# A change to a kernel

A Trainium2 kernel in raw Bass. Each change is traced through the code before it is run; then its result is given, and at the end why.

## The inputs

From the reference program:

~~~python
kernel_name = 'mk_adj_preln_d2_adj_r2_c246d4'
~~~

The reference program's inputs, by name, type and shape:

~~~text
x: float32 [32, 256, 512]
adj: float32 [256, 256]
L0_gnn_W_lang: float32 [512, 512]
L0_gnn_W_grav: float32 [512, 512]
L0_gnn_W_V: float32 [512, 512]
L0_gnn_W_O: float32 [512, 512]
L0_gnn_gate_logit: float32 []
L0_gnn_log_sigma: float32 []
L1_gnn_bias: float32 [512]
~~~

## The kernel

This version passes the check below. Parts that the changes do not touch are left out, as marked.

~~~python
from contextlib import ExitStack
import concourse.bass as bass
from concourse import mybir
F32 = mybir.dt.float32
F32R = mybir.dt.float32r
ALU = mybir.AluOpType
ACT = mybir.ActivationFunctionType
P = 128
LN_EPS = 1e-5
EPS = 1e-8
def adjacency_block(nc, x, adj, w_lang_t, w_grav_t, w_v, w_o_t, gate_logit, log_sigma, bias, out):
    B, N, D = x.shape
    DC = D // P
    NC = N // P
    GP = 2
    C = GP * NC
    PAIRS = B // GP
    assert (D, N) == (512, 256) and PAIRS % 2 == 0 and PAIRS >= 4 and DC == C == 4
    x_pairs = x.rearrange("(p g) (k r) d -> p r (g k) d", g=GP, r=P)
    out_pairs = out.rearrange("(p g) (k r) d -> p r (g k) d", g=GP, r=P)
    with ExitStack() as ctx:
        def sb(name, shape, dt=F32):
            return ctx.enter_context(nc.sbuf_tensor(name, shape, dt))
        def hi_lo(name, shape):
            return [sb(name + "_hi", shape, F32R), sb(name + "_lo", shape, F32R)]
        def sem(name):
            return ctx.enter_context(nc.semaphore(name))
        ring = [ctx.enter_context(nc.psum_tensor(f"ring{j}", [P, 512], F32)) for j in range(3)]
        rows = ctx.enter_context(nc.psum_tensor("rows", [P, GP, N], F32))
        gram = [[ctx.enter_context(nc.psum_tensor(f"gram{b}{k}", [P, 2, N], F32)) for k in range(NC)] for b in range(GP)]
        flat = lambda bank: bank[:].rearrange("p k n -> p (k n)")
        k_turned = [gram[b][0] for b in range(GP)]
        L, G = 0, 1
        PLACES = [(name, j) for name in ("yl_lo", "yg_lo", "x1_ready", "v_lo") for j in range(4)]
        TURNS_AND_OUTPUTS = [("hT_lo", 0), ("hT_lo", 1), ("out_ready", 0), ("hT_lo", 2), ("out_ready", 1), ("hT_lo", 3),
                             ("out_ready", 2), ("out_ready", 3)]
        H_TURNED = {0: (gram[0][0], 0), 1: (gram[0][1], 0), 3: (gram[1][0], 1)}
        PLACES += [place for place in TURNS_AND_OUTPUTS if place[0] != "hT_lo" or place[1] not in H_TURNED]
        assert len(PLACES) % 3 == 0
        def place_of(name, j):
            return PLACES.index((name, j))
        ident = sb("ident", [P, P])
        ones = sb("ones", [P, P])
        ones_r = sb("ones_r", [P, P], F32R)
# ... lines 45 to 54 left out
        x1 = sb("x1", [P, C, D])
# ... lines 56 to 60 left out
        kl = [kernels[:, b].rearrange("p (k n) -> p k n", k=NC) for b in range(GP)]
        kg = [kernels[:, GP + b].rearrange("p (k n) -> p k n", k=NC) for b in range(GP)]
        q_sb = sb("q_sb", [P, C, 2 * N])
        kT = [hi_lo(f"kT{b}", [P, NC, N]) for b in range(GP)]
        h1s = hi_lo("h1s", [P, C, D])
        sq_b = sb("sq_b", [P, GP, N])
        unused = adj_raw[:].rearrange("p k n -> p (k n)").bitcast(mybir.dt.bfloat16).rearrange("p (a c n) -> p a c n", a=2, c=C)
        inexact = kT[0][0][:].rearrange("p k n -> p (k n)")
        most_inexact, is_inexact = sb("most_inexact", [1, 1]), sb("is_inexact", [1, 1], mybir.dt.int32)
        def col(name, n=C, dt=F32):
            return sb("c_" + name, [P, n], dt)
# ... lines 72 to 75 left out
        nrm2, nrm2c, rn, sq = col("nrm2"), col("nrm2c"), col("rn"), col("sq")
# ... lines 77 to 83 left out
        names = """wait_carrier ld_x_0 ld_x_1 ld_x_2 ld_x_3 x_moved ld_adj ld_small ld_l_0 ld_l_1 ld_l_2 ld_l_3
# ... lines 85 to 88 left out
            c_wv_hi c_wv_lo c_wo_hi c_wo_lo mm_wvo c_vo_hi c_vo_lo c_vo_half
            stat0 var0 rstd0 norm0 h_ready mm_t hT_hi hT_lo
            mm_yl yl_hi yl_lo mm_yg yg_hi yg_lo mm_v v_hi v_lo
            mm_q q_copied mm_s dg_l dg_g nrm_c rn_ready mm_bcl kl_mask kl_sum
            mm_bcg sqb y_lin y_dist kg_exp kg_sum
            col_l col_g kg_scaled k_ready mm_kt kT_hi kT_lo
            mm_o x1_ready stat1 var1 rstd1 norm1 h1_f h1_hi h1_lo x1_bias mm_l out_ready""".split()
        S = {n: sem(n) for n in names}
        KIND = "lg"
        def after(eng, name, per, p, n):
            value = per * p + n
            if isinstance(value, int) and value <= 0:
                return
            eng.wait_ge(S[name], value)
        def standing_alone(eng):
            eng.sem_inc(S["wait_carrier"], 1)
        f = lambda t: t.bitcast(F32)
        def pairs(eng, one_pair, last_pair):
            one_pair(0, 0, first=True)
            later_pairs(eng, one_pair, last_pair)
# ... lines 109 to 111 left out
                one_pair(2 * turn + 2, 0)
            last_pair()
        def ring_bank(name, j):
            if name == "hT_lo" and j in H_TURNED:
                return flat(H_TURNED[j][0])
            return ring[place_of(name, j) % 3][:]
        GRAMS = [flat(gram[b][k]) for b in range(GP) for k in range(NC)]
        turned_bank = [GRAMS, [ring[0][:], ring[1][:], ring[2][:], flat(rows)]]
        low_banks = [(ring[0][:], ring[1][:]), (ring[2][:], flat(rows))]
        def low_place(kind, j):
            if j == 3:
                return low_banks[kind][0][:, 0:3 * P]
            return low_banks[kind][1][:, (j - 1) * P:(2 * j - 1) * P]
        LAST = PAIRS - 1
        LAST_BANKS = {
            ("x1_ready", 0): (flat(gram[0][1]), ("y_lin", GP, LAST, 1)),
            ("x1_ready", 1): (flat(gram[1][1]), ("y_lin", GP, LAST, 2)),
            ("x1_ready", 2): (flat(gram[0][0]), ("kT_lo", GP, LAST, 1)),
            ("x1_ready", 3): (flat(gram[1][0]), ("kT_lo", GP, LAST, 2)),
            ("out_ready", 0): (flat(rows), ("kl_sum", C, LAST, C)),
            ("out_ready", 1): (ring_bank("out_ready", 1), ("out_ready", C, LAST, 2)),
            ("out_ready", 2): (flat(gram[0][1]), ("x1_ready", C, LAST, 1)),
            ("out_ready", 3): (flat(gram[1][1]), ("x1_ready", C, LAST, 2)),
        }
        def is_last(q):
            return isinstance(q, int) and q == LAST
        def result_bank(name, j, q):
            return LAST_BANKS[name, j][0] if is_last(q) else ring_bank(name, j)
        def x1_of(q):
            return x_in[LAST % 2] if is_last(q) else x1
# ... lines 142 to 149 left out
        def _(sp):
            def load(p, par, c):
                sp.dma_start(x_in[par][:, c, :], x_pairs[p][:, c, :]).then_inc(S[f"ld_x_{c}"], 16)
            by_rows = lambda w: w.rearrange("(c r) e -> r c e", r=P)
            for j in range(DC):
                e = slice(j * P, (j + 1) * P)
                sp.dma_start(raw[L][:, :, e], by_rows(w_lang_t)[:, :, e]).then_inc(S[f"ld_l_{j}"], 16)
            for j in range(DC):
                e = slice(j * P, (j + 1) * P)
                sp.dma_start(raw[G][:, :, e], by_rows(w_grav_t)[:, :, e]).then_inc(S[f"ld_g_{j}"], 16)
            for c in range(C):
                load(0, 0, c)
            sp.dma_start(raw_v[:], by_rows(w_v)).then_inc(S["ld_wv"], 16)
            sp.dma_start(raw_o[:], by_rows(w_o_t)).then_inc(S["ld_wo"], 16)
            sp.dma_start(adj_raw[:], by_rows(adj)).then_inc(S["ld_adj"], 16)
            sp.wait_ge(S["c_wv_lo"], 1)
            for c in range(C):
                load(1, 1, c)
            def store(q, c):
                after(sp, "out_ready", C, q + 1, c + 1)
                sp.dma_start(out_pairs[q][:, c, :], x1_of(q)[:, c, :]).then_inc(S[f"st_out_{c}"], 16)
            def one_pair(p, par, first=False):
                if not first:
                    for c in range(C):
                        after(sp, "x_moved", C, p - 1, c + 1)
                        load(p + 1, 1 - par, c)
                    for c in range(C):
                        store(p - 1, c)
            def last_pair():
                for q in (LAST - 1, LAST):
                    for c in range(C):
                        store(q, c)
            pairs(sp, one_pair, last_pair)
            for c in range(C):
                sp.wait_ge(S[f"st_out_{c}"], 16 + 16 * PAIRS)
        @block.tensor
        def _(pe):
            def product(dst, lhs, rhs, terms, then=None, passes=((0, 0), (0, 1), (1, 0))):
                for t in range(terms):
                    for a, b in passes:
                        mm = pe.matmul(dst, lhs(a, t), rhs(b, t), start=(t == 0 and (a, b) == passes[0]),
                                       stop=(t == terms - 1 and (a, b) == passes[-1]))
                if then is not None:
                    mm.then_inc(S[then], 1)
            def bank(reader, j, p, prior=None):
                place = place_of(reader, j)
                name, j = PLACES[(place - 3) % len(PLACES)]
                ahead = {"hT_lo": 1, "x1_ready": -1}.get(name, 0)
                if prior is not None:
                    after(pe, *prior)
                else:
                    after(pe, name, 4, p + ahead - (place < 3), j + 1)
                return ring[place % 3][:]
            def turn_weights(kind):
                for j in range(DC):
                    pe.wait_ge(S[f"ld_{KIND[kind]}_{j}"], 16)
                    for c in range(DC):
                        mm = pe.transpose(turned_bank[kind][j][:, c * P:(c + 1) * P], raw[kind][:, c, j * P:(j + 1) * P], ident[:])
                    mm.then_inc(S["mm_wt_" + KIND[kind]], 1)
            def form_rows(kind):
                pe.wait_ge(S[f"wn_{KIND[kind]}_lo"], DC)
# ... lines 211 to 215 left out
            def form_low(kind):
                pe.wait_ge(S[f"a_{KIND[kind]}_hi"], DC)
                for j in range(1, DC):
                    for i in range(j):
                        mm = pe.transpose(low_place(kind, j)[:, i * P:(i + 1) * P],
                                          f(a_form[kind][0][:, i, j * P:(j + 1) * P]), ident[:])
                    mm.then_inc(S["mm_low_" + KIND[kind]], 1)
            def turn_h_chunk(p, j):
                if j == 0:
                    after(pe, "h_ready", C, p + 1, C)
                if j in H_TURNED:
                    dst, b = flat(H_TURNED[j][0]), H_TURNED[j][1]
                    after(pe, "kl_mask", GP, p, b + 1)
                    after(pe, "y_lin", GP, p, b + 1)
                else:
                    dst = bank("hT_lo", j, p)
                for c in range(C):
                    mm = pe.transpose(dst[:, c * P:(c + 1) * P], h[:, c, j * P:(j + 1) * P], ident[:])
                mm.then_inc(S["mm_t"], 1)
            def project_y(p, kind, js=range(DC)):
                for j in js:
                    name = f"y{KIND[kind]}_lo"
                    dst = bank(name, j, p)
                    if kind == L and j == 0:
                        after(pe, "v_lo", C, p - 1, C)
                    if kind == L and j == 2:
                        after(pe, "hT_lo", DC, p, 3)
                    a_hi, a_lo = a_form[kind]
                    for t in range(DC):
                        if kind == L and j == 0:
                            after(pe, "hT_hi", DC, p, t + 1)
                        pe.matmul(dst, a_hi[:, t, j * P:(j + 1) * P], hT[0][:, t, :], start=(t == 0), stop=False)
                    for t in range(j + 1):
                        mm = pe.matmul(dst, a_lo[:, t, j * P:(j + 1) * P], hT[0][:, t, :], start=False, stop=(t == j))
                    mm.then_inc(S[f"mm_y{KIND[kind]}"], 1)
            def project_v(p, js, first):
                for j in js:
                    dst = bank("v_lo", j, p, ("c_vo_lo", 0, 0, DC) if first and j < 3 else None)
                    product(dst, lambda a, t: hT[a][:, t, j * P:(j + 1) * P], lambda b, t: w_vo[b][:, t, :], DC, "mm_v",
                            ((0, 0), (0, 1), (1, 2)))
            def gram_products(p, b):
                after(pe, "yl_lo", DC, p, DC)
                after(pe, "yg_lo", DC, p, DC)
                after(pe, "hT_lo", DC, p, DC)
                after(pe, "kT_lo", GP, p - 1, b + 1)
                at = slice(b * N, (b + 1) * N)
                for k in range(NC):
                    c = NC * b + k
                    product(gram[b][k][:], lambda a, t: hT[a][:, t, c * P:(c + 1) * P], lambda a, t: y[a][:, :, t, at], DC, "mm_q")
            def mirror(p, b):
                after(pe, "q_copied", C, p, NC * (b + 1))
                for k in range(NC):
                    for kind in (G, L):
                        for j in range(NC):
                            at = kind * N + k * P
                            mm = pe.matmul(gram[b][k][:, kind, j * P:(j + 1) * P], q_sb[:, NC * b + j, at:at + P], ident[:],
                                           is_transpose=True, start=False, stop=True, skip_group_check=True)
                mm.then_inc(S["mm_s"], 1)
            def spread(column, done):
                for c in range(C):
                    b, k = divmod(c, NC)
                    mm = pe.transpose(rows[:, b, k * P:(k + 1) * P], column[:, c:c + 1].to_broadcast([P, P]), ident[:])
                mm.then_inc(S[done], 1)
            def spread_squares(p, first=False):
                if first:
                    pe.wait_ge(S["c_inexact"], 2)
                after(pe, "kl_sum", C, p - 1, C)
                after(pe, "dg_g", C, p, C)
                spread(sq, "mm_bcg")
            def spread_norms(p):
                after(pe, "sqb", 1, p, 1)
                after(pe, "rn_ready", 1, p, 1)
                spread(rn, "mm_bcl")
            def turn_k(q, bs=range(GP)):
                for b in bs:
                    after(pe, "k_ready", GP, q, b + 1)
                    if not is_last(q):
                        after(pe, "hT_lo", DC, q + 1, 4 if b else 1)
                    for m in range(NC):
                        for k in range(NC):
                            mm = pe.transpose(k_turned[b][:, m, k * P:(k + 1) * P], kl[b][:, k, m * P:(m + 1) * P], ident[:])
                    mm.then_inc(S["mm_kt"], 1)
            def free_bank(name, j, p):
                if is_last(p) and (name, j) == ("out_ready", 3):
                    return bank(name, j, p, ("v_lo", C, p, 3))
                if not is_last(p - 1):
                    return bank(name, j, p)
                dst, read = LAST_BANKS[name, j]
                after(pe, *read)
                return dst
            def attend(p, js=range(C)):
                for j in js:
                    b, k = divmod(j, NC)
                    dst = free_bank("x1_ready", j, p)
                    after(pe, "kT_lo", GP, p - 1, b + 1)
                    after(pe, "v_lo", C, p - 1, NC * (b + 1))
                    product(dst, lambda a, t: kT[b][a][:, t, k * P:(k + 1) * P], lambda a, t: v[a][:, NC * b + t, :], NC, "mm_o")
            def convolve(p, j, passes):
                b, m = divmod(j, NC)
                dst = free_bank("out_ready", j, p)
                after(pe, "h1_lo", C, p - 1, NC * (b + 1))
                product(dst, lambda a, t: adj2[a][:, t, m * P:(m + 1) * P], lambda a, t: h1s[a][:, NC * b + t, :], NC, "mm_l", passes)
            def one_pair(p, par, first=False, passes=None):
                project_y(p, L)
                if first:
                    pe.wait_ge(S["c_inexact"], 1)
                    pe.matmul(flat(rows), ones_r[:], inexact, start=True, stop=True).then_inc(S["mm_inexact"], 1)
                    pe.wait_ge(S["a_g_lo"], DC)
                    pe.wait_ge(S["a_g_twice"], DC - 1)
                    project_y(p, G)
                    pe.wait_ge(S["c_wv_lo"], 1)
                    pe.wait_ge(S["c_wo_lo"], 1)
                    for j in range(DC):
                        dst = bank("x1_ready", j, p, ("c_vo_lo", 0, 0, 1) if j == 3 else None)
                        product(dst, lambda a, t: wv_s[a][:, t, j * P:(j + 1) * P], lambda b, t: wo_s[b][:, t, :], DC, "mm_wvo")
                else:
                    project_y(p, G, (0, 1, 2))
                    turn_k(p - 1)
                    project_y(p, G, (3,))
                    attend(p)
                gram_products(p, 0)
                gram_products(p, 1)
                mirror(p, 0)
                if first:
                    pe.wait_ge(S["c_vo_half"], DC)
                project_v(p, (0,), first)
                mirror(p, 1)
                project_v(p, (1,), first)
                spread_squares(p, first)
                project_v(p, (2,), first)
                spread_norms(p)
                project_v(p, (3,), first)
                for name, j in TURNS_AND_OUTPUTS:
                    if name == "hT_lo":
                        turn_h_chunk(p, j)
                    elif not first:
                        convolve(p, j, passes)
            def last_pair(passes):
                project_y(LAST, L)
                project_y(LAST, G, (0, 1, 2))
                turn_k(LAST - 1)
                project_y(LAST, G, (3,))
                attend(LAST, (0,))
                gram_products(LAST, 0)
                attend(LAST, (1,))
                gram_products(LAST, 1)
                mirror(LAST, 0)
                attend(LAST, (2,))
                mirror(LAST, 1)
                attend(LAST, (3,))
                project_v(LAST, (0,), False)
                spread_squares(LAST)
                project_v(LAST, (1,), False)
                spread_norms(LAST)
                project_v(LAST, (2, 3), False)
                turn_k(LAST)
                convolve(LAST, 0, passes)
                attend(PAIRS, (0, 1))
                convolve(LAST, 1, passes)
                attend(PAIRS, (2, 3))
                convolve(LAST, 2, passes)
                convolve(LAST, 3, passes)
                for j in range(C):
                    convolve(PAIRS, j, passes)
# ... lines 380 to 397 left out
            def later(passes):
                later_pairs(pe, lambda p, par: one_pair(p, par, passes=passes), lambda: last_pair(passes))
# ... lines 400 to 406 left out
        def _(act):
            def round_hi(dst, src, done):
                act.activation(dst, src, ACT.Copy).then_inc(S[done], 1)
            def split_hi(p, made, place, dst, done, js=range(4)):
                for j in js:
                    after(act, made, 4, p, j + 1)
                    round_hi(dst[:, j, :], ring_bank(place, j), done)
            def split_y(p, kind, js):
                n = KIND[kind]
                split_hi(p, f"mm_y{n}", f"y{n}_lo", y[0][:, kind], f"y{n}_hi", js)
            def halve(p, made, bank, js=range(DC)):
                for j in js:
                    after(act, made, DC, p, j + 1)
                    act.activation(hT[0][:, j, :], bank(j), ACT.Copy, scale=0.5).then_inc(S["hT_hi"], 1)
            def normalise_h(p, par):
                after(act, "norm0", 1, p, 1)
                after(act, "mm_t", DC, p - 1, DC)
                if not (isinstance(p, int) and p < 2):
                    after(act, "h1_lo", C, p - 2, C)
                for c in range(C):
                    act.activation(h[:, c, :], x_in[par][:, c, :], ACT.Relu, bias=nm0[:, c:c + 1],
                                   scale=rs0[:, c:c + 1]).then_inc(S["h_ready"], 1)
# ... lines 429 to 436 left out
                        act.activation(h[:, c, :], x1_of(q)[:, c, :], ACT.Relu, **h1).then_inc(S["h1_f"], 1)
            def copy_q(p, cs):
                for c in cs:
                    after(act, "mm_q", C, p, c + 1)
                    act.activation(q_sb[:, c, :], GRAMS[c], ACT.Copy).then_inc(S["q_copied"], 1)
            def copy_sq_rows(p):
                after(act, "mm_bcg", 1, p, 1)
                act.activation(sq_b[:], rows[:], ACT.Copy).then_inc(S["sqb"], 1)
            def clamp_distance(q, b):
                after(act, "y_lin", GP, q, b + 1)
                for k in range(NC):
                    c = NC * b + k
                    act.activation(kg[b][:, k, :], kg[b][:, k, :], ACT.Relu, bias=sq[:, c:c + 1]).then_inc(S["y_dist"], 1)
            def gauss(q, b):
                after(act, "y_dist", C, q, NC * (b + 1))
                act.activation(kg[b][:], kg[b][:], ACT.Exp, scale=scal[:, NEG_INV:NEG_INV + 1]).then_inc(S["kg_exp"], 1)
            def scale_g(q, b):
                after(act, "col_g", 3 * GP, q, 3 * (b + 1))
                for k in range(NC):
                    c = NC * b + k
                    act.activation(kg[b][:, k, :], kg[b][:, k, :], ACT.Copy, scale=fac_g[:, c:c + 1]).then_inc(S["kg_scaled"], 1)
            def kernel_hi(q, bs=range(GP)):
                for b in bs:
                    after(act, "mm_kt", GP, q, b + 1)
                    round_hi(kT[b][0][:], k_turned[b][:], "kT_hi")
            def turned_weights_hi(kind):
                for j in range(DC):
                    act.wait_ge(S["mm_wt_" + KIND[kind]], j + 1)
                    round_hi(wn[kind][0][:, j, :], turned_bank[kind][j], f"wn_{KIND[kind]}_hi")
            def form_hi(kind, rows_of_a):
                for i in rows_of_a:
                    act.wait_ge(S["mm_a_" + KIND[kind]], i + 1)
                    round_hi(a_form[kind][0][:, i, i * P:D], GRAMS[i][:, i * P:D], f"a_{KIND[kind]}_hi")
# ... lines 470 to 498 left out
            def kernel_and_y(p):
                q = p - 1
                split_y(p, L, (0, 1))
                scale_g(q, 0)
                split_y(p, L, (2,))
                scale_g(q, 1)
                split_y(p, L, (3,))
                split_y(p, G, (0, 1, 2))
                kernel_hi(q)
                split_y(p, G, (3,))
            def one_pair(p, par, first=False):
                if first:
                    first_pair()
                else:
                    kernel_and_y(p)
                    copy_q(p, (0,))
                    normalise_h1(p - 1)
                    copy_q(p, (1, 2, 3))
                normalise_h(p + 1, 1 - par)
                split_hi(p, "mm_v", "v_lo", v[0], "v_hi", (0, 1))
                copy_sq_rows(p)
                clamp_distance(p, 0)
                clamp_distance(p, 1)
                split_hi(p, "mm_v", "v_lo", v[0], "v_hi", (2,))
                gauss(p, 0)
                gauss(p, 1)
                split_hi(p, "mm_v", "v_lo", v[0], "v_hi", (3,))
                halve(p + 1, "mm_t", lambda j: ring_bank("hT_lo", j))
            def last_pair():
                kernel_and_y(LAST)
                copy_q(LAST, range(C))
                split_hi(LAST, "mm_v", "v_lo", v[0], "v_hi", (0,))
                copy_sq_rows(LAST)
                for b in range(GP):
                    clamp_distance(LAST, b)
                    gauss(LAST, b)
                split_hi(LAST, "mm_v", "v_lo", v[0], "v_hi", (1,))
                normalise_h1(LAST - 1, (0,))
                scale_g(LAST, 0)
                split_hi(LAST, "mm_v", "v_lo", v[0], "v_hi", (2,))
                scale_g(LAST, 1)
                normalise_h1(LAST - 1, (1,))
                split_hi(LAST, "mm_v", "v_lo", v[0], "v_hi", (3,))
                kernel_hi(LAST)
                normalise_h1(LAST - 1, (2, 3))
                for b in range(GP):
                    normalise_h1(LAST, (NC * b, NC * b + 1), half=b)
            pairs(act, one_pair, last_pair)
        @block.vector
        def _(dve):
            def rest_lo(dst, src, hi, done):
                dve.tensor_tensor(dst, src, f(hi), ALU.subtract).then_inc(S[done], 1)
            def split_lo(p, made, place, dst, done, js=range(4)):
                for j in js:
                    after(dve, made, 4, p, j + 1)
                    rest_lo(dst[1][:, j, :], ring_bank(place, j), dst[0][:, j, :], done)
            def split_y(p, kind, js):
                n = KIND[kind]
                for j in js:
                    after(dve, f"y{n}_hi", DC, p, j + 1)
                    rest_lo(y[1][:, kind, j, :], ring_bank(f"y{n}_lo", j), y[0][:, kind, j, :], f"y{n}_lo")
# ... lines 560 to 564 left out
            def statistics(src, st, made, cs):
                for c in cs:
                    dve.bn_stats(st[:, c, :], src[:, c, :]).then_inc(S[made], 1)
# ... lines 568 to 581 left out
            def diagonals(p, b):
                after(dve, "mm_s", GP, p, b + 1)
                for kind, dst, scale, done in ((G, sq, 0.5, "dg_g"), (L, nrm2, 1.0, "dg_l")):
                    for k in range(NC):
                        c = NC * b + k
                        dve.tensor_tensor_reduce(unused[:, kind, c, :], gram[b][k][:, kind, k * P:(k + 1) * P], ident[:], scale, 0.0,
                                                 ALU.mult, ALU.add, dst[:, c:c + 1]).then_inc(S[done], 1)
            def mask_cosine(p, b):
                for k in range(NC):
                    ins = dve.scalar_tensor_tensor(out=kl[b][:, k, :], in0=gram[b][k][:, L, :], scalar=0.0, in1=mask[:, k, :],
                                                   op0=ALU.max, op1=ALU.mult)
                ins.then_inc(S["kl_mask"], 1)
            def sum_cosine(p):
                after(dve, "mm_bcl", 1, p, 1)
                for c in range(C):
                    b, k = divmod(c, NC)
                    after(dve, "kl_mask", GP, p, b + 1)
                    dve.tensor_tensor_reduce(kl[b][:, k, :], kl[b][:, k, :], rows[:, b, :], 1.0, 0.0,
                                             ALU.mult, ALU.add, sum_l[:, c:c + 1]).then_inc(S["kl_sum"], 1)
            def factor_l(p):
                n = 4
                after(dve, "kl_sum", C, p, C)
                dve.tensor_tensor(deg_l[:], rn[:], sum_l[:], ALU.mult).then_inc(S["col_l"], 1)
                after(dve, "col_l", n, p, 1)
                dve.tensor_scalar(degc_l[:], deg_l[:], EPS, None, ALU.max).then_inc(S["col_l"], 1)
                after(dve, "col_l", n, p, 2)
                dve.reciprocal(inv_l[:], degc_l[:]).then_inc(S["col_l"], 1)
                after(dve, "col_l", n, p, 3)
                dve.scalar_tensor_tensor(out=fac_l[:], in0=inv_l[:], scalar=scal[:, W_L:W_L + 1], in1=rn[:],
                                         op0=ALU.mult, op1=ALU.mult).then_inc(S["col_l"], 1)
            def distance(q, b):
                after(dve, "sqb", 1, q, 1)
                for k in range(NC):
                    ins = dve.scalar_tensor_tensor(out=kg[b][:, k, :], in0=gram[b][k][:, G, :], scalar=-1.0, in1=sq_b[:, b, :],
                                                   op0=ALU.mult, op1=ALU.add)
                ins.then_inc(S["y_lin"], 1)
            def sum_gauss(q, b):
                after(dve, "kg_exp", GP, q, b + 1)
                cs = slice(NC * b, NC * b + NC)
                for k in range(NC):
                    c = NC * b + k
                    dve.tensor_tensor_reduce(kg[b][:, k, :], kg[b][:, k, :], mask[:, k, :], 1.0, 0.0,
                                             ALU.mult, ALU.add, sum_g[:, c:c + 1]).then_inc(S["kg_sum"], 1)
                n = 3 * GP
                after(dve, "kg_sum", C, q, NC * (b + 1))
                dve.tensor_scalar(degc_g[:, cs], sum_g[:, cs], EPS, None, ALU.max).then_inc(S["col_g"], 1)
                after(dve, "col_g", n, q, 3 * b + 1)
                dve.reciprocal(inv_g[:, cs], degc_g[:, cs]).then_inc(S["col_g"], 1)
                after(dve, "col_g", n, q, 3 * b + 2)
                dve.tensor_scalar(fac_g[:, cs], inv_g[:, cs], scal[:, W_G:W_G + 1], None, ALU.mult).then_inc(S["col_g"], 1)
# ... lines 632 to 658 left out
            def finish(q, cs=range(C)):
                x1 = x1_of(q)
                for c in cs:
                    after(dve, "x1_bias", C, q, c + 1)
                    after(dve, "mm_l", C, q, c + 1)
                    dve.tensor_tensor(x1[:, c, :], x1[:, c, :], result_bank("out_ready", c, q), ALU.add).then_inc(S["out_ready"], 1)
            def square_adj():
                dve.wait_ge(S["ld_adj"], 16)
                squares = sq_b[:].rearrange("p b n -> p (b n)")
                dve.tensor_tensor(squares, adj_raw[:], adj_raw[:], ALU.mult).then_inc(S["c_adj2"], 1)
                dve.wait_ge(S["c_adj2"], 1)
                dve.tensor_copy(adj2[0][:], squares).then_inc(S["c_adj2"], 1)
                dve.wait_ge(S["c_adj2"], 2)
                rest_lo(adj2[1][:], squares, adj2[0][:], "c_adj2")
                dve.wait_ge(S["c_adj2"], 3)
                dve.tensor_scalar(inexact, f(adj2[1][:]).rearrange("p k n -> p (k n)"), 0.0, None, ALU.not_equal).then_inc(S["c_inexact"], 1)
            def scalars():
                s = lambda i: scal[:, i:i + 1]
                dve.wait_ge(S["c_exp"], 2)
                steps = [
                    lambda: dve.tensor_scalar(s(DEN), s(E_GATE), 1.0, None, ALU.add),
                    lambda: dve.reciprocal(s(W_L), s(DEN)),
                    lambda: dve.tensor_scalar(s(W_G), s(W_L), -1.0, 1.0, ALU.mult, ALU.add),
                    lambda: dve.scalar_tensor_tensor(out=s(TWO_S2), in0=s(SIGMA), scalar=2.0, in1=s(SIGMA), op0=ALU.mult, op1=ALU.mult),
                    lambda: dve.reciprocal(s(INV), s(TWO_S2)),
                    lambda: dve.tensor_scalar(s(NEG_INV), s(INV), -1.0, None, ALU.mult),
                ]
                for n, step in enumerate(steps):
                    step().then_inc(S["c_col"], 1)
                    dve.wait_ge(S["c_col"], n + 1)
# ... lines 689 to 701 left out
            dve.sem_inc(S["out_ready"], C)
# ... lines 703 to 716 left out
            def first_pair():
# ... lines 718 to 721 left out
                split_y(0, L, (2, 3))
                scalars()
                dve.wait_ge(S["mm_inexact"], 1)
                dve.tensor_reduce(most_inexact[:], rows[0:1].rearrange("p a n -> p (a n)"), mybir.AxisListType.X,
                                  ALU.max).then_inc(S["c_inexact"], 1)
                dve.wait_ge(S["c_inexact"], 2)
                dve.tensor_copy(is_inexact[:], most_inexact[:]).then_inc(S["c_inexact"], 1)
                dve.wait_ge(S["c_wo_hi"], 1)
                rest_lo(wo_s[1][:], raw_o[:], wo_s[0][:], "c_wo_lo")
# ... lines 731 to 738 left out
            def kernel_and_y(p):
                q = p - 1
                split_y(p, L, (0,))
                sum_gauss(q, 0)
                split_y(p, L, (1,))
                sum_gauss(q, 1)
                split_y(p, L, (2, 3))
                mix(q, 0)
                mix(q, 1)
                split_y(p, G, (0, 1, 2))
                kernel_lo(q)
                split_y(p, G, (3,))
            def one_pair(p, par, first=False):
                q = p - 1
                if first:
                    first_pair()
                else:
                    kernel_and_y(p)
                    residual(q)
                    mean_variance(q, st1, mv1, "stat1", "var1")
                    load_statistics(p + 1, 1 - par, range(C))
                    shift(q, mv1, rs1, nm1, "rstd1", "norm1")
                    mean_variance(p + 1, st0, mv0, "stat0", "var0")
                    split_h1(q, (0, 1))
                    shift(p + 1, mv0, rs0, nm0, "rstd0", "norm0")
                    split_h1(q, (2, 3))
                diagonals(p, 0)
                mask_cosine(p, 0)
                split_lo(p, "v_hi", "v_lo", v, "v_lo", (0,))
                diagonals(p, 1)
                mask_cosine(p, 1)
                split_lo(p, "v_hi", "v_lo", v, "v_lo", (1,))
                distance(p, 0)
                distance(p, 1)
                split_lo(p, "v_hi", "v_lo", v, "v_lo", (2,))
                sum_cosine(p)
                factor_l(p)
                split_lo(p, "v_hi", "v_lo", v, "v_lo", (3,))
                for name, j in TURNS_AND_OUTPUTS:
                    if name == "hT_lo":
                        twice_rest(p + 1, lambda j: ring_bank("hT_lo", j), (j,))
                    elif not first:
                        finish(q, (j,))
            def last_pair():
                before = LAST - 1
                v_lo = lambda j: split_lo(LAST, "v_hi", "v_lo", v, "v_lo", (j,))
                kernel_and_y(LAST)
                residual(before, (0, 1))
                diagonals(LAST, 0)
                mask_cosine(LAST, 0)
                residual(before, (2,))
                diagonals(LAST, 1)
                mask_cosine(LAST, 1)
                residual(before, (3,))
                mean_variance(before, st1, mv1, "stat1", "var1")
                v_lo(0)
                distance(LAST, 0)
                distance(LAST, 1)
                shift(before, mv1, rs1, nm1, "rstd1", "norm1")
                v_lo(1)
                sum_cosine(LAST)
                factor_l(LAST)
                sum_gauss(LAST, 0)
                v_lo(2)
                sum_gauss(LAST, 1)
                mix(LAST, 0)
                mix(LAST, 1)
                split_h1(before, (0, 1))
                v_lo(3)
                kernel_lo(LAST)
                residual(LAST, (0, 1))
                mean_variance(LAST, st1, mv1, "stat1", "var1", (0, 1))
                split_h1(before, (2, 3))
                shift(LAST, mv1, rs1, nm1, "rstd1", "norm1", (0, 1), 0)
                finish(before, (0,))
                residual(LAST, (2, 3))
                mean_variance(LAST, st1, mv1, "stat1", "var1", (2, 3))
                split_h1(LAST, (0,))
                finish(before, (1,))
                split_h1(LAST, (1,))
                finish(before, (2,))
                shift(LAST, mv1, rs1, nm1, "rstd1", "norm1", (2, 3), 1)
                affine_h1(dve, LAST, (2, 3), 1)
                split_h1(LAST, (2,))
                finish(before, (3,))
                split_h1(LAST, (3,))
                finish(LAST)
# ... lines 826 to 849 left out
                pool.tensor_scalar(nrm2c[:], nrm2[:], 2.0 * EPS * EPS, None, ALU.max).then_inc(S["nrm_c"], 1)
                after(pool, "nrm_c", 1, p, 1)
                after(pool, "col_l", 4, p - 1, 4)
                pool.tensor_tensor(rn[:], nrm2c[:], neg_half[:], ALU.pow).then_inc(S["rn_ready"], 1)
# ... lines 854 to 873 left out
            def one_pair(p, par, first=False):
                q = p - 1
                if not first:
                    move_x(q, 1 - par)
                    rstd(q, mv1, ve1, rs1, "var1", "rstd1")
                rstd_twice(p + 1)
                if not first:
                    affine_h1(pool, q)
                inverse_norms(p)
                if not first:
                    add_bias(q)
            def last_pair():
                before = LAST - 1
                move_x(before, 0)
                inverse_norms(LAST)
                rstd(before, mv1, ve1, rs1, "var1", "rstd1")
                affine_h1(pool, before)
                add_bias(before, (0, 1))
                rstd(LAST, mv1, ve1, rs1, "var1", "rstd1", (0, 1), half=0)
                add_bias(before, (2, 3))
                rstd(LAST, mv1, ve1, rs1, "var1", "rstd1", (2, 3), half=1)
                add_bias(LAST)
            pairs(pool, one_pair, last_pair)
def kernel(**inputs):
# ... lines 898 to 913 left out
    args = [nc.dram_tensor("in_" + name, a.shape, F32, kind="ExternalInput").ap() for name, a in arrays.items()]
    out = nc.dram_tensor("out", arrays["x"].shape, F32, kind="ExternalOutput").ap()
# ... lines 916 to 919 left out
~~~

## The check

Each version is built for the chip and then run in the instruction-level simulator with its race detector on. The run must end, and the outputs must be finite and agree with the reference within bounds. A version can fail by a data race, a semaphore race, a deadlock, NaN or inf, wrong values, a read of memory that it has not written, or a refusal by the build. The simulator fills memory that was never written with NaN and refuses most reads of bytes that still belong to an earlier tile.

## Change 1, to the kernel above

~~~diff
--- before.py
+++ after.py
@@ -25,8 +25,8 @@
             return [sb(name + "_hi", shape, F32R), sb(name + "_lo", shape, F32R)]
         def sem(name):
             return ctx.enter_context(nc.semaphore(name))
-        ring = [ctx.enter_context(nc.psum_tensor(f"ring{j}", [P, 512], F32)) for j in range(3)]
-        rows = ctx.enter_context(nc.psum_tensor("rows", [P, GP, N], F32))
+        RING = 4
+        ring = [ctx.enter_context(nc.psum_tensor(f"ring{j}", [P, 512], F32)) for j in range(RING)]
         gram = [[ctx.enter_context(nc.psum_tensor(f"gram{b}{k}", [P, 2, N], F32)) for k in range(NC)] for b in range(GP)]
         flat = lambda bank: bank[:].rearrange("p k n -> p (k n)")
         k_turned = [gram[b][0] for b in range(GP)]
@@ -34,9 +34,8 @@
         PLACES = [(name, j) for name in ("yl_lo", "yg_lo", "x1_ready", "v_lo") for j in range(4)]
         TURNS_AND_OUTPUTS = [("hT_lo", 0), ("hT_lo", 1), ("out_ready", 0), ("hT_lo", 2), ("out_ready", 1), ("hT_lo", 3),
                              ("out_ready", 2), ("out_ready", 3)]
-        H_TURNED = {0: (gram[0][0], 0), 1: (gram[0][1], 0), 3: (gram[1][0], 1)}
-        PLACES += [place for place in TURNS_AND_OUTPUTS if place[0] != "hT_lo" or place[1] not in H_TURNED]
-        assert len(PLACES) % 3 == 0
+        PLACES += TURNS_AND_OUTPUTS
+        assert len(PLACES) % RING == 0
         def place_of(name, j):
             return PLACES.index((name, j))
         ident = sb("ident", [P, P])
@@ -63,7 +62,12 @@
         q_sb = sb("q_sb", [P, C, 2 * N])
         kT = [hi_lo(f"kT{b}", [P, NC, N]) for b in range(GP)]
         h1s = hi_lo("h1s", [P, C, D])
-        sq_b = sb("sq_b", [P, GP, N])
+        sq_mem = nc.dram_tensor("sq_mem", [GP, P, NC], F32).ap()
+        rn_mem = nc.dram_tensor("rn_mem", [P, C], F32).ap()
+        sq_in = [q_sb[:, 0, b * N:(b + 1) * N] for b in range(GP)]
+        rn_in = q_sb[:, 1, :]
+        sq_row = [sq_in[b].rearrange("p (r k) -> p k r", k=NC) for b in range(GP)]
+        rn_row = [rn_in.rearrange("p (r c) -> p c r", c=C)[:, NC * b:NC * (b + 1), :] for b in range(GP)]
         unused = adj_raw[:].rearrange("p k n -> p (k n)").bitcast(mybir.dt.bfloat16).rearrange("p (a c n) -> p a c n", a=2, c=C)
         inexact = kT[0][0][:].rearrange("p k n -> p (k n)")
         most_inexact, is_inexact = sb("most_inexact", [1, 1]), sb("is_inexact", [1, 1], mybir.dt.int32)
@@ -89,8 +93,8 @@
             c_wv_hi c_wv_lo c_wo_hi c_wo_lo mm_wvo c_vo_hi c_vo_lo c_vo_half
             stat0 var0 rstd0 norm0 h_ready mm_t hT_hi hT_lo
             mm_yl yl_hi yl_lo mm_yg yg_hi yg_lo mm_v v_hi v_lo
-            mm_q q_copied mm_s dg_l dg_g nrm_c rn_ready mm_bcl kl_mask kl_sum
-            mm_bcg sqb y_lin y_dist kg_exp kg_sum
+            mm_q q_copied mm_s dg_l dg_g nrm_c rn_ready kl_mask kl_sum
+            put_sq ld_sq put_rn ld_rn y_lin y_dist kg_exp kg_sum
             col_l col_g kg_scaled k_ready mm_kt kT_hi kT_lo
             mm_o x1_ready stat1 var1 rstd1 norm1 h1_f h1_hi h1_lo x1_bias mm_l out_ready""".split()
         S = {n: sem(n) for n in names}
@@ -112,12 +116,10 @@
                 one_pair(2 * turn + 2, 0)
             last_pair()
         def ring_bank(name, j):
-            if name == "hT_lo" and j in H_TURNED:
-                return flat(H_TURNED[j][0])
-            return ring[place_of(name, j) % 3][:]
+            return ring[place_of(name, j) % RING][:]
         GRAMS = [flat(gram[b][k]) for b in range(GP) for k in range(NC)]
-        turned_bank = [GRAMS, [ring[0][:], ring[1][:], ring[2][:], flat(rows)]]
-        low_banks = [(ring[0][:], ring[1][:]), (ring[2][:], flat(rows))]
+        turned_bank = [GRAMS, [bank[:] for bank in ring]]
+        low_banks = [(ring[0][:], ring[1][:]), (ring[2][:], ring[3][:])]
         def low_place(kind, j):
             if j == 3:
                 return low_banks[kind][0][:, 0:3 * P]
@@ -128,7 +130,7 @@
             ("x1_ready", 1): (flat(gram[1][1]), ("y_lin", GP, LAST, 2)),
             ("x1_ready", 2): (flat(gram[0][0]), ("kT_lo", GP, LAST, 1)),
             ("x1_ready", 3): (flat(gram[1][0]), ("kT_lo", GP, LAST, 2)),
-            ("out_ready", 0): (flat(rows), ("kl_sum", C, LAST, C)),
+            ("out_ready", 0): (ring_bank("out_ready", 0), ("out_ready", C, LAST, 3)),
             ("out_ready", 1): (ring_bank("out_ready", 1), ("out_ready", C, LAST, 2)),
             ("out_ready", 2): (flat(gram[0][1]), ("x1_ready", C, LAST, 1)),
             ("out_ready", 3): (flat(gram[1][1]), ("x1_ready", C, LAST, 2)),
@@ -165,6 +167,21 @@
             sp.wait_ge(S["c_wv_lo"], 1)
             for c in range(C):
                 load(1, 1, c)
+            def spread_rows(p):
+                def put_squares(b):
+                    after(sp, "dg_g", C, p, NC * (b + 1))
+                    sp.dma_start(sq_mem[b], sq[:, NC * b:NC * (b + 1)]).then_inc(S["put_sq"], 16)
+                def bring_squares(b):
+                    after(sp, "put_sq", 16 * GP, p, 16 * (b + 1))
+                    sp.dma_start(sq_in[b], sq_mem[b].rearrange("r k -> (r k)").unsqueeze(0).broadcast_to([P, N])).then_inc(S["ld_sq"], 16)
+                put_squares(0)
+                bring_squares(0)
+                put_squares(1)
+                after(sp, "rn_ready", 1, p, 1)
+                sp.dma_start(rn_mem, rn[:]).then_inc(S["put_rn"], 16)
+                bring_squares(1)
+                after(sp, "put_rn", 16, p, 16)
+                sp.dma_start(rn_in, rn_mem.rearrange("r c -> (r c)").unsqueeze(0).broadcast_to([P, GP * N])).then_inc(S["ld_rn"], 16)
             def store(q, c):
                 after(sp, "out_ready", C, q + 1, c + 1)
                 sp.dma_start(out_pairs[q][:, c, :], x1_of(q)[:, c, :]).then_inc(S[f"st_out_{c}"], 16)
@@ -173,9 +190,12 @@
                     for c in range(C):
                         after(sp, "x_moved", C, p - 1, c + 1)
                         load(p + 1, 1 - par, c)
+                spread_rows(p)
+                if not first:
                     for c in range(C):
                         store(p - 1, c)
             def last_pair():
+                spread_rows(LAST)
                 for q in (LAST - 1, LAST):
                     for c in range(C):
                         store(q, c)
@@ -193,13 +213,13 @@
                     mm.then_inc(S[then], 1)
             def bank(reader, j, p, prior=None):
                 place = place_of(reader, j)
-                name, j = PLACES[(place - 3) % len(PLACES)]
+                name, j = PLACES[(place - RING) % len(PLACES)]
                 ahead = {"hT_lo": 1, "x1_ready": -1}.get(name, 0)
                 if prior is not None:
                     after(pe, *prior)
                 else:
-                    after(pe, name, 4, p + ahead - (place < 3), j + 1)
-                return ring[place % 3][:]
+                    after(pe, name, 4, p + ahead - (place < RING), j + 1)
+                return ring[place % RING][:]
             def turn_weights(kind):
                 for j in range(DC):
                     pe.wait_ge(S[f"ld_{KIND[kind]}_{j}"], 16)
@@ -223,12 +243,7 @@
             def turn_h_chunk(p, j):
                 if j == 0:
                     after(pe, "h_ready", C, p + 1, C)
-                if j in H_TURNED:
-                    dst, b = flat(H_TURNED[j][0]), H_TURNED[j][1]
-                    after(pe, "kl_mask", GP, p, b + 1)
-                    after(pe, "y_lin", GP, p, b + 1)
-                else:
-                    dst = bank("hT_lo", j, p)
+                dst = bank("hT_lo", j, p)
                 for c in range(C):
                     mm = pe.transpose(dst[:, c * P:(c + 1) * P], h[:, c, j * P:(j + 1) * P], ident[:])
                 mm.then_inc(S["mm_t"], 1)
@@ -238,8 +253,6 @@
                     dst = bank(name, j, p)
                     if kind == L and j == 0:
                         after(pe, "v_lo", C, p - 1, C)
-                    if kind == L and j == 2:
-                        after(pe, "hT_lo", DC, p, 3)
                     a_hi, a_lo = a_form[kind]
                     for t in range(DC):
                         if kind == L and j == 0:
@@ -271,33 +284,18 @@
                             mm = pe.matmul(gram[b][k][:, kind, j * P:(j + 1) * P], q_sb[:, NC * b + j, at:at + P], ident[:],
                                            is_transpose=True, start=False, stop=True, skip_group_check=True)
                 mm.then_inc(S["mm_s"], 1)
-            def spread(column, done):
-                for c in range(C):
-                    b, k = divmod(c, NC)
-                    mm = pe.transpose(rows[:, b, k * P:(k + 1) * P], column[:, c:c + 1].to_broadcast([P, P]), ident[:])
-                mm.then_inc(S[done], 1)
-            def spread_squares(p, first=False):
-                if first:
-                    pe.wait_ge(S["c_inexact"], 2)
-                after(pe, "kl_sum", C, p - 1, C)
-                after(pe, "dg_g", C, p, C)
-                spread(sq, "mm_bcg")
-            def spread_norms(p):
-                after(pe, "sqb", 1, p, 1)
-                after(pe, "rn_ready", 1, p, 1)
-                spread(rn, "mm_bcl")
             def turn_k(q, bs=range(GP)):
                 for b in bs:
                     after(pe, "k_ready", GP, q, b + 1)
-                    if not is_last(q):
-                        after(pe, "hT_lo", DC, q + 1, 4 if b else 1)
                     for m in range(NC):
                         for k in range(NC):
                             mm = pe.transpose(k_turned[b][:, m, k * P:(k + 1) * P], kl[b][:, k, m * P:(m + 1) * P], ident[:])
                     mm.then_inc(S["mm_kt"], 1)
             def free_bank(name, j, p):
                 if is_last(p) and (name, j) == ("out_ready", 3):
-                    return bank(name, j, p, ("v_lo", C, p, 3))
+                    return bank(name, j, p, ("v_lo", C, p, 4))
+                if is_last(p) and (name, j) == ("out_ready", 1):
+                    return bank(name, j, p, ("v_lo", C, p, 1))
                 if not is_last(p - 1):
                     return bank(name, j, p)
                 dst, read = LAST_BANKS[name, j]
@@ -319,7 +317,8 @@
                 project_y(p, L)
                 if first:
                     pe.wait_ge(S["c_inexact"], 1)
-                    pe.matmul(flat(rows), ones_r[:], inexact, start=True, stop=True).then_inc(S["mm_inexact"], 1)
+                    pe.wait_ge(S["hT_lo"], DC)
+                    pe.matmul(GRAMS[3], ones_r[:], inexact, start=True, stop=True).then_inc(S["mm_inexact"], 1)
                     pe.wait_ge(S["a_g_lo"], DC)
                     pe.wait_ge(S["a_g_twice"], DC - 1)
                     project_y(p, G)
@@ -334,6 +333,8 @@
                     project_y(p, G, (3,))
                     attend(p)
                 gram_products(p, 0)
+                if first:
+                    pe.wait_ge(S["c_inexact"], 2)
                 gram_products(p, 1)
                 mirror(p, 0)
                 if first:
@@ -341,9 +342,7 @@
                 project_v(p, (0,), first)
                 mirror(p, 1)
                 project_v(p, (1,), first)
-                spread_squares(p, first)
                 project_v(p, (2,), first)
-                spread_norms(p)
                 project_v(p, (3,), first)
                 for name, j in TURNS_AND_OUTPUTS:
                     if name == "hT_lo":
@@ -364,9 +363,7 @@
                 mirror(LAST, 1)
                 attend(LAST, (3,))
                 project_v(LAST, (0,), False)
-                spread_squares(LAST)
                 project_v(LAST, (1,), False)
-                spread_norms(LAST)
                 project_v(LAST, (2, 3), False)
                 turn_k(LAST)
                 convolve(LAST, 0, passes)
@@ -437,11 +434,11 @@
                         act.activation(h[:, c, :], x1_of(q)[:, c, :], ACT.Relu, **h1).then_inc(S["h1_f"], 1)
             def copy_q(p, cs):
                 for c in cs:
+                    if c == 0:
+                        after(act, "kl_sum", C, p - 1, C)
+                        after(act, "y_lin", GP, p - 1, GP)
                     after(act, "mm_q", C, p, c + 1)
                     act.activation(q_sb[:, c, :], GRAMS[c], ACT.Copy).then_inc(S["q_copied"], 1)
-            def copy_sq_rows(p):
-                after(act, "mm_bcg", 1, p, 1)
-                act.activation(sq_b[:], rows[:], ACT.Copy).then_inc(S["sqb"], 1)
             def clamp_distance(q, b):
                 after(act, "y_lin", GP, q, b + 1)
                 for k in range(NC):
@@ -516,7 +513,6 @@
                     copy_q(p, (1, 2, 3))
                 normalise_h(p + 1, 1 - par)
                 split_hi(p, "mm_v", "v_lo", v[0], "v_hi", (0, 1))
-                copy_sq_rows(p)
                 clamp_distance(p, 0)
                 clamp_distance(p, 1)
                 split_hi(p, "mm_v", "v_lo", v[0], "v_hi", (2,))
@@ -528,7 +524,6 @@
                 kernel_and_y(LAST)
                 copy_q(LAST, range(C))
                 split_hi(LAST, "mm_v", "v_lo", v[0], "v_hi", (0,))
-                copy_sq_rows(LAST)
                 for b in range(GP):
                     clamp_distance(LAST, b)
                     gauss(LAST, b)
@@ -586,17 +581,18 @@
                         c = NC * b + k
                         dve.tensor_tensor_reduce(unused[:, kind, c, :], gram[b][k][:, kind, k * P:(k + 1) * P], ident[:], scale, 0.0,
                                                  ALU.mult, ALU.add, dst[:, c:c + 1]).then_inc(S[done], 1)
+            by_chunk = lambda row: row.rearrange("p (k r) -> p k r", r=P)
             def mask_cosine(p, b):
                 for k in range(NC):
                     ins = dve.scalar_tensor_tensor(out=kl[b][:, k, :], in0=gram[b][k][:, L, :], scalar=0.0, in1=mask[:, k, :],
                                                    op0=ALU.max, op1=ALU.mult)
                 ins.then_inc(S["kl_mask"], 1)
             def sum_cosine(p):
-                after(dve, "mm_bcl", 1, p, 1)
+                after(dve, "ld_rn", 16, p, 16)
                 for c in range(C):
                     b, k = divmod(c, NC)
                     after(dve, "kl_mask", GP, p, b + 1)
-                    dve.tensor_tensor_reduce(kl[b][:, k, :], kl[b][:, k, :], rows[:, b, :], 1.0, 0.0,
+                    dve.tensor_tensor_reduce(by_chunk(kl[b][:, k, :]), by_chunk(kl[b][:, k, :]), rn_row[b], 1.0, 0.0,
                                              ALU.mult, ALU.add, sum_l[:, c:c + 1]).then_inc(S["kl_sum"], 1)
             def factor_l(p):
                 n = 4
@@ -610,9 +606,9 @@
                 dve.scalar_tensor_tensor(out=fac_l[:], in0=inv_l[:], scalar=scal[:, W_L:W_L + 1], in1=rn[:],
                                          op0=ALU.mult, op1=ALU.mult).then_inc(S["col_l"], 1)
             def distance(q, b):
-                after(dve, "sqb", 1, q, 1)
+                after(dve, "ld_sq", 16 * GP, q, 16 * (b + 1))
                 for k in range(NC):
-                    ins = dve.scalar_tensor_tensor(out=kg[b][:, k, :], in0=gram[b][k][:, G, :], scalar=-1.0, in1=sq_b[:, b, :],
+                    ins = dve.scalar_tensor_tensor(out=by_chunk(kg[b][:, k, :]), in0=by_chunk(gram[b][k][:, G, :]), scalar=-1.0, in1=sq_row[b],
                                                    op0=ALU.mult, op1=ALU.add)
                 ins.then_inc(S["y_lin"], 1)
             def sum_gauss(q, b):
@@ -664,7 +660,7 @@
                     dve.tensor_tensor(x1[:, c, :], x1[:, c, :], result_bank("out_ready", c, q), ALU.add).then_inc(S["out_ready"], 1)
             def square_adj():
                 dve.wait_ge(S["ld_adj"], 16)
-                squares = sq_b[:].rearrange("p b n -> p (b n)")
+                squares = x1[:, 0, :]
                 dve.tensor_tensor(squares, adj_raw[:], adj_raw[:], ALU.mult).then_inc(S["c_adj2"], 1)
                 dve.wait_ge(S["c_adj2"], 1)
                 dve.tensor_copy(adj2[0][:], squares).then_inc(S["c_adj2"], 1)
@@ -722,7 +718,7 @@
                 split_y(0, L, (2, 3))
                 scalars()
                 dve.wait_ge(S["mm_inexact"], 1)
-                dve.tensor_reduce(most_inexact[:], rows[0:1].rearrange("p a n -> p (a n)"), mybir.AxisListType.X,
+                dve.tensor_reduce(most_inexact[:], GRAMS[3][0:1], mybir.AxisListType.X,
                                   ALU.max).then_inc(S["c_inexact"], 1)
                 dve.wait_ge(S["c_inexact"], 2)
                 dve.tensor_copy(is_inexact[:], most_inexact[:]).then_inc(S["c_inexact"], 1)
@@ -767,8 +763,8 @@
                 split_lo(p, "v_hi", "v_lo", v, "v_lo", (0,))
                 diagonals(p, 1)
                 mask_cosine(p, 1)
+                distance(p, 0)
                 split_lo(p, "v_hi", "v_lo", v, "v_lo", (1,))
-                distance(p, 0)
                 distance(p, 1)
                 split_lo(p, "v_hi", "v_lo", v, "v_lo", (2,))
                 sum_cosine(p)
~~~

### Trace

1. Hunks in order.
 - The `rows` bank becomes a fourth ring bank `ring3`. `PLACES` grows to 24 entries and all h turns of `turn_h_chunk` go to the ring.
 - `sq_b` goes. DRAM `sq_mem`, `rn_mem` and landing views in `q_sb[:, 0]`, `q_sb[:, 1]` appear.
 - Semaphores `mm_bcl mm_bcg sqb` go; `put_sq ld_sq put_rn ld_rn` come.
 - `turned_bank`, `low_banks` and `LAST_BANKS[out_ready,0]` use `ring`.
 - SP gets `spread_rows`, before the stores.
 - PE: `bank` uses RING; the hT waits in `project_y` and `turn_k` and the `spread` functions go; two `free_bank` exceptions stand; the inexact product moves to `GRAMS[3]`.
 - ACT: `copy_q` waits on `kl_sum` and `y_lin`; `copy_sq_rows` goes.
 - DVE: `sum_cosine` and `distance` read `q_sb` views; `squares` is in `x1[:, 0]`; `distance(p, 0)` moves before `split_lo` 1.

2. Ring places: yl 0-3, yg 4-7, x1 8-11, v 12-15, hT0 16, hT1 17, out0 18, hT2 19, out1 20, hT3 21, out2 22, out3 23. 24 % 4 = 0. Middle trip p=2: yl0 waits for out1, value 4·1+2=6. `finish(q)` on a base of 4 gives 4(q+1)+c+1, so out1 of q=0 gives 6. yl1 waits for hT3: 4·2+4=12, the turn for pair 2. v waits for x1_ready at 4(p-1)+j+1, matching `attend(p)`. The steady ring agrees.

3. First trip: does the skipped out place leave a reader uncovered? In pair 0 ring0 last holds hT0. Pair 1's yl0 gets out_ready ≥ 2, already met by `dve.sem_inc(S["out_ready"], C)`. But hT3 at place 21 waited for hT1, hT_lo ≥ 6, and PE issues yl0 later, so hT0's DVE read is done. Ring2 last held v2, covered by `after(pe, "v_lo", C, p - 1, C)`. Ring3 last held hT2; yl1's wait of 8 precedes yl3. These are closed.

4. Setup: w_vo product j=3 lands in ring3 where yg3 was, with prior `c_vo_lo` ≥ 1. Is yg_lo 4 read by then? `c_vo_lo` is produced after product 0, but its order against `split_y(0, G, ...)` lies in the omitted lines of `first_pair`. It cannot be decided here. v3 in pair 0 gets x1_ready at a non-positive value, but v0 already waited for `c_vo_lo` ≥ 4, which covers bank 3 too.

5. Last trip. convolve(LAST,0) is ring2, wait v_lo 4L+3 (v2). convolve(LAST,1) is ring0 with hT0 skipped; wait v_lo 4L+1 names v0. convolve(LAST,2) is ring2 after out_ready 4L+1. convolve(LAST,3) is ring3, wait v_lo 4L+4 names v3. convolve(PAIRS,0) reuses ring2 after 4L+3, which is finish(LAST-1) chunk 2. convolve(PAIRS,1) reuses ring0 after 4L+2. All match.

6. Gram banks: the removed hT waits in `turn_k` guarded turned h, which is no longer there. `k_ready` follows `mix`, after `distance` and `mask_cosine`. For the inexact product, `hT_lo` ≥ DC precedes it and `c_inexact` ≥ 2 precedes `gram_products(0, 1)`, so the later overwrite is held. The earlier use of GRAMS[3] in setup is in omitted lines.

7. `q_sb` as landing area. mirror(p,0) reads chunks 0 and 1, mirror(p,1) chunks 2 and 3. `bring_squares(0)` follows dg_g ≥ 4p+2, which follows mm_s ≥ 2p+1, so mirror(p,0) is over. `copy_q(p+1)` waits kl_sum 4p+4 and y_lin 2p+2, so DVE has read both rows. No overlap remains. Layout: sq_mem[b] flattens to r·2+k, viewed `(r k) -> k r`; rn flattens to r·4+c, sliced at 2b. `by_chunk` orders kernel columns as (k, r). The values agree, and the one PSUM input of `distance` is legal.

8. DRAM and columns: `bring_squares(0)` waits put_sq ≥ 32p+16 with only put 0 outstanding; put 1 is issued after that. put_sq ≥ 32p+32 needs both. `rn` is rewritten only after col_l 4, which follows ld_rn. ld_rn carries one DMA per pair, and pair p+1's is issued after its rn_ready, itself after that col_l. These counts are unambiguous.

9. Now ld_sq. Two DMAs per pair increment it: bring 0 and bring 1, each `.then_inc(S["ld_sq"], 16)`. `distance(p, 0)` waits 32p+16. Can bring 1 be in flight while bring 0 is? Between them SP waits dg_g ≥ 4p+4, rn_ready ≥ p+1 and put_sq ≥ 32p+32. dg_g comes from `diagonals(p, 1)`, which DVE issues before `distance(p, 0)`; rn_ready needs the diagonals and the Pool, and col_l of pair p-1; put_sq counts only puts. None of these waits names `ld_sq`. So no wait on `ld_sq` itself holds bring 1 behind bring 0.

10. Numbers for p=0, if both were in flight: 8 engine completions of bring 0 plus 8 of bring 1 would make 16, and `distance(0, 0)` would start with part of `q_sb[:, 0, 0:256]` not landed. The DMA page of the Trainium skill states that completion is not FIFO per issuing engine, and that two DMAs in flight sharing one semaphore can pass the earlier wait early. Does queue order on SP rescue it? Not by itself, by the same page. The x loads and the stores keep one semaphore per chunk, `ld_x_{c}` and `st_out_{c}`; this one is shared with an intermediate wait. The wait of 32p+32 is sound; the one of 32p+16 is in doubt unless bring 0 is shown to have landed before bring 1 is issued. The last pair has the same shape.

11. Deadlock: SP in pair p does loads, spread_rows(p), then stores(p-1). dg_g(p) does not need store(p-1). PE, ACT and DVE orders in the turns match. rn_ready(p) needs only Pool work whose DVE and ACT inputs precede `diagonals(p, 0)`, as far as the printed lines show. No cycle appears.

12. `squares` in `x1[:, 0]`: the Pool fills x1 in pair 1, after inverse_norms(0), which needs DVE diagonals issued after `square_adj`. Any alias of x1 is in unprinted lines.

13. Weighing: ring reuse, data layout and the `q_sb` reuse hold on printed lines. The standing doubt is the `ld_sq` wait at 32p+16, already in pair 0. A race detector would be expected to report it as a semaphore race before any value differs. The remaining doubts are the hidden order of `c_vo_lo` against yg3, and whether the detector treats one queue's DMAs as ordered. The forecast is a semaphore race.

Verdict before the run: it fails with a semaphore race (chance of passing: 27 in 100).

### Result

The version passed the check.

## Why change 1 passed

A near version failed with a data race:

~~~text
PsumBankConflict: PSUM bank conflict (core 0): PE WRITE(ring2) and the earlier DVE READ(ring2) both use PSUM bank 2, partitions 0-31, and nothing orders them: the earlier instruction is DVE instruction #1668 and engine PE is only synchronized with DVE instructions through #1667.
Prior Instruction I-4027 : DVE TensorTensor wait:S[mm_l]>=59 out=[dt.float32@x1_set+1024:[[2048, 128], [1, 512]]] in=[dt.float32@x1_set+1024:[[2048, 128], [1, 512]], dt.float32@ring2_set:[[512, 128], [1, 512]]] op=AluOpType.add  update:S[out_ready]++1
[cut]
~~~

From that version to this one:

~~~diff
--- before.py
+++ after.py
@@ -131,5 +131,5 @@
             ("x1_ready", 2): (flat(gram[0][0]), ("kT_lo", GP, LAST, 1)),
             ("x1_ready", 3): (flat(gram[1][0]), ("kT_lo", GP, LAST, 2)),
-            ("out_ready", 0): (ring_bank("out_ready", 0), ("out_ready", C, LAST, 1)),
+            ("out_ready", 0): (ring_bank("out_ready", 0), ("out_ready", C, LAST, 3)),
             ("out_ready", 1): (ring_bank("out_ready", 1), ("out_ready", C, LAST, 2)),
             ("out_ready", 2): (flat(gram[0][1]), ("x1_ready", C, LAST, 1)),
~~~

The easiest place to break is the tail of the four-bank ring. Place 18, `("out_ready", 0)`, gives ring2 and so does place 22, `("out_ready", 2)`. `convolve(PAIRS, 0, passes)` therefore overwrites the bank of `convolve(LAST, 2, passes)`, whose reader is `finish(before, (2,))`.

The near message's `S[mm_l]>=59` is 4·14+3, so q=14, c=2 and LAST=15. `dve.sem_inc(S["out_ready"], C)` adds a base of 4, so that add raises `out_ready` to 63. The near version's `("out_ready", C, LAST, 1)` waited only for 61, the read of chunk 0. PE was known to be past DVE #1667, not #1668: the reported pair. `("out_ready", C, LAST, 3)` waits for 63 and closes it.

The other tail reuses hold: ring0 waits `("v_lo", C, p, 1)` and then 62, and ring3 waits `("v_lo", C, p, 4)`. The rule, that the wait must cover the bank's last reader, comes from the code and the message.

The checker reported nothing on `ld_sq`. Before `bring_squares(1)` SP waits `put_sq` ≥ 32p+32, so for `put_squares(1)`, which it issued after `bring_squares(0)` on the same queue, and by the DMA page of the Trainium skill each engine's increment lands only after its earlier writes, so the two loads are not in flight together; on a chip, not run.

The trace in hindsight. The forecast was wrong. Steps 9 and 10 looked for a wait on `ld_sq` between the two loads and missed what `put_sq` ≥ 32p+32 shows of `bring_squares(0)`. Step 13 then assumed that the checker reports the `ld_sq` wait at 32p+16, while listing that as a doubt. Likely it takes `put_sq` ≥ 32p+32 as showing that `bring_squares(0)` has landed; no message shows this. The pass by itself does not clear the chip.

Step 10's contrast, "The x loads and the stores keep one semaphore per chunk", is not refuted for the x loads by the printed lines. In the later pairs SP issues `load(p + 1, 1 - par, c)` only after `spread_rows(p - 1)` has waited for `dg_g` of pair p-1, and from pair 1 on the Vector engine issues `load_statistics(p + 1, 1 - par, range(C))` before `diagonals(p, 0)`, so the earlier load has most likely landed by then. The bodies of `load_statistics` and `rstd_twice`, and the place of `c_wv_lo` in the first pair, are not printed, so the x loads give no evidence on how the checker treats two loads in flight on one semaphore.

Step 5 had the real risk right: ring2 is reused after 4L+3.

To carry over. When a bank ring changes size, recompute for each hand-written tail exception which read last used that bank and what semaphore value it gives. Judge two DMAs of one queue sharing a semaphore separately for the checker and for the chip.
